# A change to a kernel

A Trainium2 kernel in raw Bass. Each change is traced through the code before it is run; then its result is given, and at the end why.

## The inputs

The reference program's inputs, by name, type and shape:

~~~text
x: float32 [2, 512, 128]
ctx_1024: float32 [2, 32, 128]
mask_BxS2_ik0: int32 [2, 32]
L0_xattn_Wq: float32 [128, 128]
L0_xattn_bq: float32 [128]
L0_xattn_Wk: float32 [128, 128]
L0_xattn_bk: float32 [128]
L0_xattn_Wv: float32 [128, 128]
L0_xattn_bv: float32 [128]
L0_xattn_Wo: float32 [128, 128]
L0_xattn_bo: float32 [128]
L0_ffn_shared_w1: float32 [512, 128]
L0_ffn_shared_b1: float32 [512]
L0_ffn_shared_w2: float32 [128, 512]
L0_ffn_shared_b2: float32 [128]
L0_ffn_router_w: float32 [8, 128]
L0_ffn_router_b: float32 [8]
L0_ffn_spec_w1: float32 [8, 512, 128]
L0_ffn_spec_b1: float32 [8, 512]
L0_ffn_spec_w2: float32 [8, 128, 512]
L0_ffn_spec_b2: float32 [8, 128]
~~~

## The kernel

This version passes the check below. Parts that the changes do not touch are left out, as marked.

~~~python
from contextlib import ExitStack
import concourse.bass as bass
from concourse import mybir
ALU = mybir.AluOpType
ACT = mybir.ActivationFunctionType
F32 = mybir.dt.float32
F32R = mybir.dt.float32r
I32 = mybir.dt.int32
U32 = mybir.dt.uint32
AX_X = mybir.AxisListType.X
P = 128
HEADS, HD = 16, 8
NEG = -1e30
EPS = 1e-5
C_WK, C_WV, C_WQ, C_WO = 0, P, 2 * P, 3 * P
C_CTX = 4 * P
HALF = 3
PLAIN = 1
def xattn_moe_kernel(nc, x, params, rows, mask, experts, out):
    B, S, D = x.shape
    KEYS = mask.shape[1] // B
    HK = HEADS * KEYS
    T = S // P
    NT = B * T
    NE = experts.shape[0]
    R = NE - 1
    F = experts.shape[2] // 2
    FC = F // P
    HC = HK // P
    HG = P // KEYS
    VC = HG * (HD + 1)
    SCALE = float(HD) ** -0.5
    C_CTX4 = C_CTX + B * KEYS
    C_BQ = C_CTX4 + B * P
    C_BK = C_BQ + 1
    C_WR = C_BQ + 2
    C_B1 = C_WR + R
    C_B2 = C_B1 + NE * FC
    R_BO, R_BR, R_BV = 0, P, P + R
    LAST = NE - 1
    assert params.shape[1] == C_B2 + NE and S == 512 and D == P and HK == 512
    assert B == 2 and HALF % 2 == 1 and (LAST - HALF - 1) % 2 == 0
    combt_dram = nc.dram_tensor("combt_scratch", [R, B, S], F32, kind="Internal").ap()
    def slot(e):
        return e % 2 if e else 2
    with ExitStack() as ctx:
        def sb(name, shape, dt=F32):
            return ctx.enter_context(nc.sbuf_tensor(name, shape, dt))
        def sem(name):
            return ctx.enter_context(nc.semaphore(name))
        par = sb("par", [P, C_B2 + NE])
        rowb = sb("rowb", [P, rows.shape[1]])
        maskb = sb("maskb", [P, B * KEYS], I32)
        ident = sb("ident", [P, P])
        headmask = sb("headmask", [P, HEADS, KEYS])
        groupmask = sb("groupmask", [P, HG])
        iota8 = sb("iota8", [P, R])
        neghalf = sb("neghalf", [P, T])
# ... lines 59 to 74 left out
        kbd_lo = sb("kbd_lo", [P, B, HEADS, KEYS], F32R)
        vb = sb("vb", [P, B, P])
        groupany = sb("groupany", [P, B, HG])
        vaug = sb("vaug", [P, B, HC, HG, HD + 1])
        isvalid = sb("isvalid", [P, B * KEYS])
        anyvalid = sb("anyvalid", [P, B])
        maskrow = sb("maskrow", [1, B, HK], F32R)
        ones_r = sb("ones_r", [1, P], F32R)
# ... lines 83 to 116 left out
        ps = [ctx.enter_context(nc.psum_tensor(f"ps{i}", [P, 1024], F32)) for i in range(4)]
        def bank(i):
            return ps[i // 2][:, 512 * (i % 2):512 * (i % 2) + 512]
        QP = ((0, (0, 1), 5, 1), (0, (2, 3), 0, 2), (1, (0, 1, 2, 3), 0, 1))
        SB = (3, 4)
        TB = 5
        NB = (0, 4)
        MB = (6, 7, 2)
        O_, OT_, Y_ = slice(0, HC * VC), slice(256, 384), slice(384, 512)
        DB = (2, 3, 2, 6, 7, 5)
        BB = ((2, 3), (6, 7))
        params_in, biases_in, rows_in, mask_in = (
            sem("params_in"), sem("biases_in"), sem("rows_in"), sem("mask_in"))
        x_in = [sem(f"x_in{b}") for b in range(B)]
        ident_ready, headmask_ready, groupmask_ready, neghalf_ready, iota_ready, ones_ready = (
            sem("ident_ready"), sem("headmask_ready"), sem("groupmask_ready"), sem("neghalf_ready"),
            sem("iota_ready"), sem("ones_ready"))
        xb_ready = sem("xb_ready")
        k_psum, v_psum, k_ready, khi_ready, klo_ready, kbd_ready = (
            sem("k_psum"), sem("v_psum"), sem("k_ready"), sem("khi_ready"), sem("klo_ready"), sem("kbd_ready"))
        valid_ready, any_ready, maskrow_ready = sem("valid_ready"), sem("any_ready"), sem("maskrow_ready")
        groupany_ready, vb_ready, vaug_ready = sem("groupany_ready"), sem("vb_ready"), sem("vaug_ready")
        wr_hi_ready, wr_ready = sem("wr_hi_ready"), sem("wr_ready")
        st_done = [sem(f"ln{k}_stats") for k in range(2)]
# ... lines 141 to 171 left out
        def columns(n):
            return slice(QP[n][1][0] * P, (QP[n][1][-1] + 1) * P)
        HALVE = (slice(0, S // 2), slice(S // 2, S))
        def unit(e):
            return e + HALF
        def hidden_bank(u, f):
            return bank(f if u == 2 * HALF - 1 else f % 2)
        def scaled_after(e, b):
            return 2 * (HALF - 1) + 2 * (e - HALF) + b + 1
        HALVES = [(e, b) for b in range(B) for e in range(HALF)]
        SCALED = {(e, b): b * (HALF - 1) + e for e, b in HALVES}
        block = ctx.enter_context(nc.Block())
        @block.sync
        def _(sp):
            sp.dma_start(xin[:, 0], x[0].rearrange("(p t) d -> p t d", t=T)).then_inc(x_in[0], 16)
            sp.dma_start(xin[:, 1], x[1].rearrange("(p t) d -> p t d", t=T)).then_inc(x_in[1], 16)
            def load_weights(e, s):
                sp.dma_start(wst[:, s], experts[e]).then_inc(w_in[s], 16)
            def load_comb(e, s):
                sp.dma_start(combb[:, s], combt_dram[e - 1].partition_broadcast(P)).then_inc(comb_in[s], 16)
            for e in range(HALF):
                load_weights(e, slot(e))
            sp.dma_start(par[:, C_B1:C_B2 + NE], params[:, C_B1:C_B2 + NE]).then_inc(biases_in, 16)
            for b in range(B):
                if b == 1:
                    for e in (HALF, HALF + 1):
                        sp.wait_ge(wlo_done[1], e - 1)
                        if PLAIN > e - 2:
                            sp.wait_ge(down_done, FC * (e - 1))
                        load_weights(e, e % 2)
                sp.wait_ge(combt_ready, b + 1)
                sp.dma_start(combt_dram[:, b], combt[:, b]).then_inc(combt_stored[b], 16)
                sp.wait_ge(combt_stored[b], 16)
                for e in range(1, HALF):
                    sp.dma_start(combb[:, e % 2, b],
                                 combt_dram[e - 1, b:b + 1].partition_broadcast(P)).then_inc(half_comb_in[e, b], 16)
            sp.wait_ge(scaled_done, SCALED[HALF - 2, 1])
            load_comb(HALF, 1)
            with sp.Fori(0, (LAST - HALF - 1) // 2) as i:
                e = i * 2 + HALF
                for j in range(2):
                    sp.wait_ge(wlo_done[1], e + j + 1)
                    load_weights(e + j + 2, 1 - j)
                    sp.wait_ge(scaled_done, scaled_after(e + j - 1, 1))
                    load_comb(e + j + 1, j)
            for b in range(B):
                sp.wait_ge(fin_done, T * (b + 1))
                sp.dma_start(out[b].rearrange("(p t) d -> p t d", t=T), fin[:, b]).then_inc(out_stored, 16)
            sp.wait_ge(out_stored, 16 * B)
        @block.gpsimd
        def _(pool):
            pool.memset(ident[:], 0.0).then_inc(ident_ready, 1)
            pool.memset(neghalf[:], -0.5).then_inc(neghalf_ready, 1)
            pool.memset(headmask[:], 1.0).then_inc(headmask_ready, 1)
            pool.memset(groupmask[:], 1.0).then_inc(groupmask_ready, 1)
            def keep(tile, ready, n, base, pattern, channel):
                pool.wait_ge(ready, n)
                pool.affine_select(out=tile, in_=tile, compare_op=ALU.is_ge, fill=0.0, base=base,
                                   pattern=pattern, channel_multiplier=channel).then_inc(ready, 1)
            pool.wait_ge(ident_ready, 1)
            pool.affine_select(out=ident[:], in_=ident[:], compare_op=ALU.not_equal, fill=1.0, base=0,
                               pattern=[[-1, P]], channel_multiplier=1).then_inc(ident_ready, 1)
            keep(headmask[:], headmask_ready, 1, 0, [[-HD, HEADS], [0, KEYS]], 1)
            keep(headmask[:], headmask_ready, 2, HD - 1, [[HD, HEADS], [0, KEYS]], -1)
            keep(groupmask[:], groupmask_ready, 1, 0, [[-KEYS, HG]], 1)
            keep(groupmask[:], groupmask_ready, 2, KEYS - 1, [[KEYS, HG]], -1)
            pool.iota(iota8[:], pattern=[[1, R]], base=0, channel_multiplier=0,
                      allow_small_or_imprecise_dtypes=True).then_inc(iota_ready, 1)
            def rstd_of(k, b):
                pool.wait_ge(ve_done[k], b + 1)
                pool.tensor_tensor(rstd[:, k, b], vareps[:, k, b], neghalf[:], ALU.pow).then_inc(rs_done[k], 1)
            def block_k(b):
                for part, source in ((kbd_hi, k_hi), (kbd_lo, k_lo)):
                    pool.tensor_tensor(part[:, b], headmask[:],
                                       source[:, b * KEYS:(b + 1) * KEYS].unsqueeze(1)
                                       .broadcast_to([P, HEADS, KEYS]), ALU.mult).then_inc(kbd_ready, 1)
            def mask_row(b):
                pool.tensor_scalar(maskrow[:, b].rearrange("p (h k) -> p h k", h=HEADS),
                                   isvalid[0:1, b * KEYS:(b + 1) * KEYS].unsqueeze(1)
                                   .broadcast_to([1, HEADS, KEYS]),
                                   -NEG, NEG, ALU.mult, ALU.add).then_inc(maskrow_ready, 1)
            def add_bo(b):
                pool.wait_ge(rows_in, 16)
                pool.wait_ge(x_in[b], 16)
                pool.tensor_tensor(xb[:, b], xin[:, b],
                                   rowb[:, R_BO:R_BO + P].unsqueeze(1).broadcast_to([P, T, P]),
                                   ALU.add).then_inc(xb_ready, 1)
            def split_w_lo(e, s, n):
                part = slice(n * F, (n + 1) * F)
                pool.wait_ge(whi_done[n], e + 1)
                pool.tensor_tensor(w_lo[s][:, part], wst[:, s, part], w_hi[s][:, part].bitcast(F32),
                                   ALU.subtract).then_inc(wlo_done[n], 1)
            def accumulate(b, n, before):
                pool.wait_ge(scaled_done, n)
                if before is not None:
                    pool.wait_ge(acc_done, before)
                pool.tensor_tensor(acc[:, b], acc[:, b], scaled[:, b], ALU.add).then_inc(acc_done, 1)
            pool.wait_ge(neghalf_ready, 1)
            rstd_of(0, 0)
# ... lines 271 to 288 left out
            for e, b in HALVES:
# ... lines 290 to 293 left out
                if e:
                    accumulate(b, SCALED[e, b], SCALED[e, b] - 1 if e > 1 else None)
                if (e, b) == (HALF - 2, B - 1):
                    split_w_lo(HALF, 1, 1)
# ... lines 298 to 309 left out
        def _(act):
            act.dma_start(par[:, 0:C_B1], params[:, 0:C_B1]).then_inc(params_in, 16)
            act.dma_start(rowb[:], rows.partition_broadcast(P)).then_inc(rows_in, 16)
            act.dma_start(maskb[:], mask.partition_broadcast(P)).then_inc(mask_in, 16)
            def copy_xt0(n):
                b, tiles, norm_bank, _ = QP[n]
                act.wait_ge(tr_done[0], n + 1)
                act.activation(xt0[:, b, columns(n)], bank(norm_bank)[:, columns(n)], ACT.Copy).then_inc(xt0_done, 1)
            def q_high(n):
                b, tiles, _, q_bank = QP[n]
                act.wait_ge(q_psum, n + 1)
                act.activation(q_hi[:, b, columns(n)], bank(q_bank)[:, columns(n)], ACT.Identity,
                               bias=par[:, C_BQ:C_BQ + 1]).then_inc(qhi_done, 1)
            def exp(i):
                act.wait_ge(shift_done, i + 1)
                act.activation(probs[:, i % T], probs[:, i % T], ACT.Exp).then_inc(exp_done, 1)
                if i == NT - 1:
                    act.wait_ge(neghalf_ready, 1)
                    act.activation(gelu_warm[:], neghalf[:], ACT.Gelu_apprx_tanh)
            def copy_probt(i):
                act.wait_ge(ptr_done, i + 1)
                if i >= 2:
                    act.wait_ge(o_done, i - 1)
                act.activation(probt[:, i % 2], bank(TB), ACT.Copy).then_inc(probt_done, 1)
            def copy_ont(i):
                act.wait_ge(ot_done, i + 1)
                if i >= 2:
                    act.wait_ge(y_done, i - 1)
                act.activation(ont[:, i % 2], bank(MB[i % 3])[:, OT_], ACT.Copy).then_inc(ont_done, 1)
            def xt_high(b):
                act.wait_ge(tr_done[1], b + 1)
                act.activation(xt_hi[:, b], bank(NB[b]), ACT.Copy).then_inc(xhi_done, 1)
            def router_tanh(b):
                act.wait_ge(gap_ready, b + 1)
                act.activation(tanhgap[:, b], gap[:, b], ACT.Tanh, scale=0.5).then_inc(tanh_ready, 1)
            def copy_combt(b):
                act.wait_ge(combt_psum, b + 1)
                act.activation(combt[:, b], bank(TB)[0:R], ACT.Copy).then_inc(combt_ready, 1)
            def gelu_half(u, f):
                e, b = HALVES[u]
# ... lines 350 to 360 left out
                        act.wait_ge(down_done, FC * (u - 1) + f + 1)
                    act.activation(h_hi[:, f, dst], src, ACT.Gelu_apprx_tanh, bias=b1).then_inc(hhi_done, 1)
            def take_b1(e, s):
                act.activation(b1cur[:, s], par[:, bass.ds(C_B1 + e * FC, FC)], ACT.Copy).then_inc(b1_ready, 1)
            def gelu(e, s, f):
                src = ps[f % 2][:]
                b1 = b1cur[:, s, f:f + 1]
                act.wait_ge(b1_ready, e - HALF + 1)
                act.wait_ge(up_done, FC * unit(e) + f + 1)
                act.wait_ge(hlo_done, FC * (unit(e) - 1 - PLAIN) + f + 1)
                act.activation(h_full[:, f], src, ACT.Gelu_apprx_tanh, bias=b1).then_inc(gelu_done, 1)
                act.wait_ge(down_done, FC * (unit(e) - 1) + f + 1)
                act.activation(h_hi[:, f], src, ACT.Gelu_apprx_tanh, bias=b1).then_inc(hhi_done, 1)
            copy_xt0(0)
            copy_xt0(1)
            q_high(0)
            q_high(1)
            def attention_step(s):
                if 3 <= s < NT + 3:
                    copy_ont(s - 3)
                if 1 <= s <= NT:
                    copy_probt(s - 1)
                if s == 2:
                    q_high(2)
                if s < NT:
                    exp(s)
                if s == 0:
                    copy_xt0(2)
            for s in range(T + 5):
                attention_step(s)
            xt_high(0)
            attention_step(T + 5)
            act.wait_ge(biases_in, 16)
            for u in range(2 * HALF):
                for f in range(FC):
                    gelu_half(u, f)
                    if (u, f) == (0, 0):
                        attention_step(T + 6)
                    if (u, f) == (0, 1):
                        router_tanh(0)
                    if (u, f) == (0, 3):
                        copy_combt(0)
                    if (u, f) == (1, 1):
                        xt_high(1)
                    if (u, f) == (2, 2):
                        router_tanh(1)
                    if (u, f) == (3, 1):
                        copy_combt(1)
            take_b1(HALF, 1)
            for f in range(FC):
                gelu(HALF, 1, f)
            take_b1(HALF + 1, 0)
            with act.Fori(0, (LAST - HALF - 1) // 2) as i:
                e = i * 2 + HALF
                for j in range(2):
                    for f in range(FC):
                        gelu(e + j + 1, j, f)
                    take_b1(e + j + 2, 1 - j)
            for f in range(FC):
                gelu(LAST, 0, f)
            for b in range(B):
                act.wait_ge(last_down, b + 1)
                for h in range(2):
                    act.activation(lastt[:, b, HALVE[h]], bank(4 + b)[:, HALVE[h]], ACT.Identity,
                                   bias=par[:, C_B2 + LAST:C_B2 + LAST + 1]).then_inc(lastt_done, 1)
        @block.vector
        def _(dve):
            dve.memset(ones_r[:].bitcast(F32), 1.0).then_inc(ones_ready, 1)
            def tile_stats(k, b, t, src):
                dve.bn_stats(stats[:, t], src[:, b, t]).then_inc(st_done[k], 1)
            def tile_meanvar(k, b, t):
                dve.wait_ge(st_done[k], T * b + t + 1)
                dve.bn_aggr(mv[:, k, b, t], stats[:, t]).then_inc(mv_done[k], 1)
            def var_eps(k, b):
                dve.wait_ge(mv_done[k], T * (b + 1))
                dve.tensor_scalar(vareps[:, k, b], mv[:, k, b, :, 1], EPS, None, ALU.add).then_inc(ve_done[k], 1)
            def norm(k, b, src):
                dve.wait_ge(rs_done[k], b + 1)
                for t in range(T):
                    dve.tensor_scalar(xn[:, b, t], src[:, b, t], mv[:, k, b, t, 0:1], rstd[:, k, b, t:t + 1],
                                      ALU.subtract, ALU.mult).then_inc(xn_done[k], 1)
            def heads(ap):
                return ap.rearrange("p (h k) -> p h k", h=HEADS)
            def q_low(n):
                b, tiles, _, q_bank = QP[n]
                dve.wait_ge(qhi_done, n + 1)
                dve.scalar_tensor_tensor(out=q_lo[:, b, columns(n)], in0=bank(q_bank)[:, columns(n)],
                                         scalar=par[:, C_BQ:C_BQ + 1], in1=q_hi[:, b, columns(n)].bitcast(F32),
                                         op0=ALU.add, op1=ALU.subtract).then_inc(qlo_done, 1)
            def shift(i):
                sc = heads(bank(SB[i % 2]))
                dve.wait_ge(scores_done, i + 1)
                dve.tensor_reduce(rowmax[:, i % 2], sc, AX_X, ALU.max).then_inc(max_done, 1)
                dve.wait_ge(max_done, i + 1)
                if i >= T:
                    dve.wait_ge(ptr_done, i - T + 1)
                dve.tensor_tensor(heads(probs[:, i % T]), sc,
                                  rowmax[:, i % 2].unsqueeze(2).broadcast_to([P, HEADS, KEYS]),
                                  ALU.subtract).then_inc(shift_done, 1)
            def normalise(i):
                o = bank(MB[i % 3])[:, O_].rearrange("p (h c) -> p h c", h=HEADS)
                dve.wait_ge(o_done, i + 1)
                dve.reciprocal(rrow[:, i % 2], o[:, :, HD]).then_inc(recip_done, 1)
                dve.wait_ge(recip_done, i + 1)
                if i >= 2:
                    dve.wait_ge(ot_done, i - 1)
                dve.tensor_tensor(on[:, i % 2].rearrange("p (h d) -> p h d", h=HEADS), o[:, :, 0:HD],
                                  rrow[:, i % 2].unsqueeze(2).broadcast_to([P, HEADS, HD]),
                                  ALU.mult).then_inc(on_done, 1)
            def residual(i):
                dve.wait_ge(y_done, i + 1)
                dve.wait_ge(xb_ready, i // T + 1)
                dve.tensor_tensor(x2[:, i // T, i % T], bank(MB[i % 3])[:, Y_], xb[:, i // T, i % T],
                                  ALU.add).then_inc(x2_done, 1)
            def xt_low(b):
                dve.wait_ge(xhi_done, b + 1)
                dve.tensor_tensor(xt_lo[:, b], bank(NB[b]), xt_hi[:, b].bitcast(F32),
                                  ALU.subtract).then_inc(xlo_done, 1)
            def split_w_hi(e, s, n):
                part = slice(n * F, (n + 1) * F)
                if isinstance(e, int) and e < HALF:
                    dve.wait_ge(w_in[s], 16)
                else:
                    dve.wait_ge(w_in[s], e * 8 + (8 if s == 1 else 0))
                    dve.wait_ge((up_done, down_done)[n], FC * (e + 2))
                dve.tensor_copy(w_hi[s][:, part], wst[:, s, part]).then_inc(whi_done[n], 1)
            def route_top(b):
                dve.wait_ge(logit_psum, b + 1)
                lg = bank(TB)[:, 0:2 * T * R].rearrange("p (t e) -> p t e", t=T)
                dve.tensor_tensor(loghi[:, b], lg[:, :, 0:R],
                                  rowb[:, R_BR:R_BR + R].unsqueeze(1).broadcast_to([P, T, R]),
                                  ALU.add).then_inc(loghi_ready, 1)
                dve.wait_ge(loghi_ready, b + 1)
                dve.tensor_tensor(logits[:, b], lg[:, :, R:2 * R], loghi[:, b], ALU.add).then_inc(logit_ready, 1)
                dve.wait_ge(logit_ready, b + 1)
                for t in range(T):
                    dve.max(top8[:, b, t], logits[:, b, t]).then_inc(top_ready, 1)
                dve.wait_ge(top_ready, T * (b + 1))
                dve.tensor_tensor(gap[:, b], top8[:, b, :, 1], top8[:, b, :, 0], ALU.subtract).then_inc(gap_ready, 1)
                for t in range(T):
                    dve.max_index(idx8[:, b, t], top8[:, b, t], logits[:, b, t]).then_inc(idx_ready, 1)
            def route_weights(b):
# ... lines 503 to 505 left out
                for n, sign in enumerate((-0.5, 0.5)):
                    dve.tensor_scalar(w12[:, b, :, n], tanhgap[:, b], sign, 0.5, ALU.mult,
                                      ALU.add).then_inc(w12_ready, 1)
                dve.wait_ge(idxf_ready, b + 1)
                dve.tensor_tensor(hot[:, b],
                                  iota8[:].unsqueeze(1).unsqueeze(1).broadcast_to([P, T, 2, R]),
                                  idxf[:, b].unsqueeze(3).broadcast_to([P, T, 2, R]),
                                  ALU.is_equal).then_inc(hot_ready, 1)
                dve.wait_ge(w12_ready, 2 * (b + 1))
                dve.wait_ge(hot_ready, b + 1)
                dve.tensor_tensor(hotw[:, b], hot[:, b], w12[:, b].unsqueeze(3).broadcast_to([P, T, 2, R]),
                                  ALU.mult).then_inc(hotw_ready, 1)
                dve.wait_ge(hotw_ready, b + 1)
                dve.tensor_tensor(comb[:, b], hotw[:, b, :, 0], hotw[:, b, :, 1], ALU.add).then_inc(comb_ready, 1)
            dve.wait_ge(x_in[0], 16)
            for t in range(T):
                tile_stats(0, 0, t, xin)
            for t in range(T):
                tile_meanvar(0, 0, t)
            var_eps(0, 0)
            dve.wait_ge(k_psum, 1)
            dve.tensor_scalar(k_full[:], bank(MB[1])[:, 0:B * KEYS], par[:, C_BK:C_BK + 1], SCALE,
                              ALU.add, ALU.mult).then_inc(k_ready, 1)
            dve.wait_ge(k_ready, 1)
            dve.tensor_copy(k_hi[:].bitcast(F32R), k_full[:]).then_inc(khi_ready, 1)
            dve.wait_ge(khi_ready, 1)
            dve.tensor_tensor(k_lo[:], k_full[:], k_hi[:], ALU.subtract).then_inc(klo_ready, 1)
            norm(0, 0, xin)
            dve.wait_ge(x_in[1], 16)
            for t in range(T):
                tile_stats(0, 1, t, xin)
            for t in range(T):
                tile_meanvar(0, 1, t)
            var_eps(0, 1)
            dve.wait_ge(mask_in, 16)
            dve.tensor_scalar(isvalid[:], maskb[:], 0.0, None, ALU.not_equal).then_inc(valid_ready, 1)
            dve.wait_ge(valid_ready, 1)
            dve.tensor_reduce(anyvalid[:], isvalid[:].rearrange("p (b k) -> p b k", b=B), AX_X,
                              ALU.max).then_inc(any_ready, 1)
            split_w_hi(0, slot(0), 0)
            q_low(0)
            q_low(1)
            dve.wait_ge(v_psum, 1)
            dve.wait_ge(rows_in, 16)
            for b in range(B):
                dve.tensor_tensor(vb[:, b], bank(MB[0])[:, b * P:(b + 1) * P], rowb[:, R_BV:R_BV + P],
                                  ALU.add).then_inc(vb_ready, 1)
            dve.wait_ge(groupmask_ready, 3)
            dve.wait_ge(any_ready, 1)
            for b in range(B):
                dve.tensor_scalar(groupany[:, b], groupmask[:], anyvalid[:, b:b + 1], None,
                                  ALU.mult).then_inc(groupany_ready, 1)
            for b in range(B):
                dve.tensor_copy(vaug[:, b, :, :, HD],
                                groupmask[:].unsqueeze(1).broadcast_to([P, HC, HG])).then_inc(vaug_ready, 1)
            dve.wait_ge(vb_ready, B)
            dve.wait_ge(groupany_ready, B)
            for b in range(B):
                for c in range(HC):
                    dve.tensor_tensor(vaug[:, b, c, :, 0:HD],
                                      vb[:, b, c * HG * HD:(c + 1) * HG * HD].rearrange("p (h d) -> p h d", h=HG),
                                      groupany[:, b].unsqueeze(2).broadcast_to([P, HG, HD]),
                                      ALU.mult).then_inc(vaug_ready, 1)
            def attention_step(s):
                if s >= 4:
                    b, t = divmod(s - 4, T)
                    dve.wait_ge(x2_done, s - 3)
                    tile_stats(1, b, t, x2)
                    if t == T - 1:
                        tile_meanvar(1, b, t)
                        var_eps(1, b)
                if s < NT:
                    shift(s)
                if s == 2:
                    q_low(2)
                if s >= 4 and t < T - 1:
                    tile_meanvar(1, b, t)
                if s == T + 3:
                    norm(1, 0, x2)
                if 2 <= s < NT + 2:
                    normalise(s - 2)
                if 3 <= s < NT + 3:
                    residual(s - 3)
            for s in range(T + 5):
                attention_step(s)
                if s == 0:
                    norm(0, 1, xin)
                if s in (2, 3):
                    split_w_hi(s - 1, slot(s - 1), 0)
# ... lines 595 to 610 left out
            def start_sum(b, u):
                dve.wait_ge(down_done, FC * (u + 1))
                dve.tensor_scalar(acc[:, b], bank(DB[u]), par[:, C_B2:C_B2 + 1], None,
                                  ALU.add).then_inc(acc_init, 1)
            def weigh_half(u):
                e, b = HALVES[u]
                dve.wait_ge(down_done, FC * (u + 1))
                dve.wait_ge(half_comb_in[e, b], 16)
                if e > 1:
                    dve.wait_ge(acc_done, SCALED[e, b] - 1)
                dve.scalar_tensor_tensor(out=scaled[:, b], in0=bank(DB[u]), scalar=par[:, C_B2 + e:C_B2 + e + 1],
                                         in1=combb[:, e % 2, b], op0=ALU.add, op1=ALU.mult).then_inc(scaled_done, 1)
            def h_low_half(u, f):
                dst = slice(HALVES[u][1] * S, (HALVES[u][1] + 1) * S)
                dve.wait_ge(gelu_done, FC * u + f + 1)
                dve.wait_ge(hhi_done, FC * (u - PLAIN) + f + 1)
                dve.tensor_tensor(h_lo[:, f, dst], h_full[:, f, dst], h_hi[:, f, dst].bitcast(F32),
                                  ALU.subtract).then_inc(hlo_done, 1)
            for u in range(PLAIN, 2 * HALF):
                for f in range(FC):
                    if f == FC - 1 and u > 0:
                        if HALVES[u - 1][0]:
                            weigh_half(u - 1)
                        else:
                            start_sum(HALVES[u - 1][1], u - 1)
                    h_low_half(u, f)
                    if (u, f) == (1, 1):
                        xt_low(1)
                    if (u, f) == (2, 1):
                        route_top(1)
                    if (u, f) == (2, 3):
                        route_weights(1)
                    if (u, f) == (2 * HALF - 1, 0):
                        split_w_hi(HALF, 1, 0)
            def h_low(e, f):
                dve.wait_ge(gelu_done, FC * unit(e) + f + 1)
                dve.wait_ge(hhi_done, FC * (unit(e) - PLAIN) + f + 1)
                dve.tensor_tensor(h_lo[:, f], h_full[:, f], h_hi[:, f].bitcast(F32),
                                  ALU.subtract).then_inc(hlo_done, 1)
            def weigh(e, s):
                b2 = par[:, bass.ds(C_B2 + e, 1)]
                dve.wait_ge(down_done, FC * (unit(e) + 1))
                dve.wait_ge(comb_in[s], e * 8 - (8 if s == 1 else 16))
                for b in range(B):
                    dve.wait_ge(acc_done, scaled_after(e - 1, b))
                    dve.scalar_tensor_tensor(out=scaled[:, b], in0=ps[2 + s][:, b * S:(b + 1) * S], scalar=b2,
                                             in1=combb[:, s, b], op0=ALU.add, op1=ALU.mult).then_inc(scaled_done, 1)
            split_w_hi(HALF, 1, 1)
            h_low(HALF, 0)
            split_w_hi(HALF + 1, 0, 0)
            for f in range(1, FC):
                h_low(HALF, f)
            weigh_half(2 * HALF - 1)
            with dve.Fori(0, (LAST - HALF - 1) // 2) as i:
                e = i * 2 + HALF
                for j in range(2):
                    h_low(e + j + 1, 0)
                    split_w_hi(e + j + 2, 1 - j, 0)
                    split_w_hi(e + j + 1, j, 1)
                    for f in range(1, FC):
                        h_low(e + j + 1, f)
                    weigh(e + j, 1 - j)
            h_low(LAST, 0)
            split_w_hi(LAST, 0, 1)
            for f in range(1, FC - 1):
                h_low(LAST, f)
            weigh(LAST - 1, 1)
            h_low(LAST, FC - 1)
            for b in range(B):
                dve.wait_ge(acct_done, b + 1)
                dve.tensor_tensor(base[:, b].rearrange("p t d -> p (t d)"), bank(b),
                                  x2[:, b].rearrange("p t d -> p (t d)"), ALU.add).then_inc(base_done, 1)
            for b in range(B):
                dve.wait_ge(base_done, b + 1)
                for t in range(T):
                    dve.wait_ge(back_done, 2 * b + t // 2 + 1)
                    dve.scalar_tensor_tensor(out=fin[:, b, t], in0=bank(BB[b][t // 2])[:, t * P:(t + 1) * P],
                                             scalar=comb[:, b, t, LAST - 1:LAST], in1=base[:, b, t],
                                             op0=ALU.mult, op1=ALU.add).then_inc(fin_done, 1)
        @block.tensor
        def _(pe):
            def transpose_first(n):
                b, tiles, norm_bank, _ = QP[n]
                if n == 2:
                    pe.wait_ge(xt0_done, 2)
                for t in tiles:
                    pe.wait_ge(xn_done[0], T * b + t + 1)
                    mm = pe.transpose(bank(norm_bank)[:, t * P:(t + 1) * P], xn[:, b, t], ident[:])
                mm.then_inc(tr_done[0], 1)
            def project_q(n):
                b, tiles, _, q_bank = QP[n]
                pe.wait_ge(xt0_done, n + 1)
                if n == 2:
                    pe.wait_ge(qlo_done, 1)
                pe.matmul(bank(q_bank)[:, columns(n)], par[:, C_WQ:C_WQ + P], xt0[:, b, columns(n)],
                          start=True, stop=True).then_inc(q_psum, 1)
            def transpose_second(b):
                for t in range(T):
                    pe.wait_ge(xn_done[1], T * b + t + 1)
                    mm = pe.transpose(bank(NB[b])[:, t * P:(t + 1) * P], xn[:, b, t], ident[:])
                mm.then_inc(tr_done[1], 1)
            def scores(i):
                b, t = divmod(i, T)
                for n, (part_b, tiles, _, _) in enumerate(QP):
                    if (b, t) == (part_b, tiles[0]):
                        pe.wait_ge(qlo_done, n + 1)
                if t == 0:
                    pe.wait_ge(kbd_ready, 2 * (b + 1))
                    pe.wait_ge(maskrow_ready, b + 1)
                if i >= 2:
                    pe.wait_ge(shift_done, i - 1)
                qh, ql = (a[:, b, t * P:(t + 1) * P] for a in (q_hi, q_lo))
                kh, kl = (a[:, b].rearrange("p h k -> p (h k)") for a in (kbd_hi, kbd_lo))
                o = bank(SB[i % 2])
                pe.matmul(o, ones_r[:], maskrow[:, b], start=True, stop=False)
                pe.matmul(o, qh, kl, start=False, stop=False)
                pe.matmul(o, ql, kh, start=False, stop=False)
                pe.matmul(o, qh, kh, start=False, stop=True).then_inc(scores_done, 1)
            def transpose_probs(i):
                pe.wait_ge(exp_done, i + 1)
                if i >= 1:
                    pe.wait_ge(probt_done, i)
                for c in range(HC):
                    mm = pe.transpose(bank(TB)[:, c * P:(c + 1) * P], probs[:, i % T, c * P:(c + 1) * P], ident[:])
                mm.then_inc(ptr_done, 1)
            def attend(i):
                pe.wait_ge(probt_done, i + 1)
                if i == 0:
                    pe.wait_ge(vaug_ready, B + B * HC)
                if i == 2:
                    pe.wait_ge(qlo_done, 2)
                if i > 2:
                    pe.wait_ge(x2_done, i - 2)
                for c in range(HC):
                    mm = pe.matmul(bank(MB[i % 3])[:, c * VC:(c + 1) * VC], probt[:, i % 2, c * P:(c + 1) * P],
                                   vaug[:, i // T, c].rearrange("p h c -> p (h c)"), start=True, stop=True)
                mm.then_inc(o_done, 1)
            def transpose_on(i):
                pe.wait_ge(on_done, i + 1)
                pe.transpose(bank(MB[i % 3])[:, OT_], on[:, i % 2], ident[:]).then_inc(ot_done, 1)
            def project_out(i):
                pe.wait_ge(ont_done, i + 1)
                pe.matmul(bank(MB[i % 3])[:, Y_], ont[:, i % 2], par[:, C_WO:C_WO + P],
                          start=True, stop=True).then_inc(y_done, 1)
            def router(b):
                pe.wait_ge(xlo_done, b + 1)
                pe.wait_ge(probt_done, NT)
                for t in range(T):
                    o = bank(TB)[:, t * 2 * R:(t + 1) * 2 * R]
                    pe.matmul(o, xt_lo[:, b, t * P:(t + 1) * P], wr2[:], start=True, stop=False)
                    mm = pe.matmul(o, xt_hi[:, b, t * P:(t + 1) * P], wr2[:], start=False, stop=True)
                mm.then_inc(logit_psum, 1)
            def transpose_comb(b):
                pe.wait_ge(comb_ready, b + 1)
                for t in range(T):
                    mm = pe.transpose(bank(TB)[0:R, t * P:(t + 1) * P], comb[:, b, t], ident[:])
                mm.then_inc(combt_psum, 1)
            def up_half(u, f):
                e, b = HALVES[u]
                if f == 0:
                    pe.wait_ge(wlo_done[0], e + 1)
                    pe.wait_ge(xlo_done, b + 1)
                n = FC * u + f - 1
                if n > 0 and n <= FC * PLAIN:
                    pe.wait_ge(gelu_done, n)
                elif n > 0:
                    pe.wait_ge(hhi_done, n - FC * PLAIN)
                if u == 2 * HALF - 1 and f == 2:
                    pe.wait_ge(scaled_done, SCALED[HALVES[2]])
                wh, wl = (w[slot(e)][:, f * P:(f + 1) * P] for w in (w_hi, w_lo))
                o = hidden_bank(u, f)
                pe.matmul(o, wl, xt_hi[:, b], start=True, stop=False)
                pe.matmul(o, wh, xt_lo[:, b], start=False, stop=False)
                pe.matmul(o, wh, xt_hi[:, b], start=False, stop=True).then_inc(up_done, 1)
            def down_half(u, f):
                e, b = HALVES[u]
                o = bank(DB[u])
                if f == 0:
                    if u == 0:
                        pe.wait_ge(x2_done, NT - 2)
                    if u == 1:
                        pe.wait_ge(shift_done, NT)
                    if u == 2:
                        pe.wait_ge(acc_init, 1)
                    if u == 3:
                        pe.wait_ge(x2_done, NT - 1)
                    if u == 4:
                        pe.wait_ge(x2_done, NT)
                    if u == 5:
                        pe.wait_ge(combt_ready, B)
                w2 = slice(F + f * P, F + (f + 1) * P)
                dst = slice(b * S, (b + 1) * S)
                first, last = f == 0, f == FC - 1
                if u < PLAIN:
                    pe.wait_ge(gelu_done, FC * u + f + 1)
                    pe.matmul(o, wst[:, slot(e), w2], h_full[:, f, dst], start=first,
                              stop=last).then_inc(down_done, 1)
                else:
                    pe.wait_ge(wlo_done[1], e + 1)
                    pe.wait_ge(hlo_done, FC * (u - PLAIN) + f + 1)
                    pe.matmul(o, w_lo[slot(e)][:, w2], h_hi[:, f, dst], start=first, stop=False)
                    pe.matmul(o, w_hi[slot(e)][:, w2], h_lo[:, f, dst], start=False, stop=False)
                    pe.matmul(o, w_hi[slot(e)][:, w2], h_hi[:, f, dst], start=False,
                              stop=last).then_inc(down_done, 1)
            def up(e, s, f):
                if f == 0:
                    pe.wait_ge(wlo_done[0], e + 1)
                pe.wait_ge(hhi_done, FC * (unit(e) - PLAIN) + (f - 1))
                wh, wl = (w[s][:, f * P:(f + 1) * P] for w in (w_hi, w_lo))
                for b in range(B):
                    o = ps[f % 2][:, b * S:(b + 1) * S]
                    pe.matmul(o, wl, xt_hi[:, b], start=True, stop=False)
                    pe.matmul(o, wh, xt_lo[:, b], start=False, stop=False)
                    mm = pe.matmul(o, wh, xt_hi[:, b], start=False, stop=True)
                mm.then_inc(up_done, 1)
            def down(e, s, f):
                if f == 0:
                    pe.wait_ge(scaled_done, scaled_after(e - 2, 1))
                    pe.wait_ge(wlo_done[1], e + 1)
                pe.wait_ge(hlo_done, FC * (unit(e) - PLAIN) + f + 1)
                wh, wl = (w[s][:, F + f * P:F + (f + 1) * P] for w in (w_hi, w_lo))
                for b in range(B):
                    o = ps[2 + s][:, b * S:(b + 1) * S]
                    hh, hl = (h[:, f, b * S:(b + 1) * S] for h in (h_hi, h_lo))
                    pe.matmul(o, wl, hh, start=(f == 0), stop=False)
                    pe.matmul(o, wh, hl, start=False, stop=False)
                    mm = pe.matmul(o, wh, hh, start=False, stop=(f == FC - 1))
                mm.then_inc(down_done, 1)
            pe.wait_ge(params_in, 16)
            pe.matmul(bank(MB[1])[:, 0:B * KEYS], par[:, C_WK:C_WK + P],
                      par[:, C_CTX:C_CTX + B * KEYS], start=True, stop=True).then_inc(k_psum, 1)
            for b in range(B):
                mm = pe.matmul(bank(MB[0])[:, b * P:(b + 1) * P], par[:, C_CTX4 + b * P:C_CTX4 + (b + 1) * P],
                               par[:, C_WV:C_WV + P], start=True, stop=True)
            mm.then_inc(v_psum, 1)
            pe.wait_ge(ident_ready, 2)
            transpose_first(0)
            transpose_first(1)
            project_q(0)
            project_q(1)
            pe.wait_ge(ones_ready, 1)
            scores(0)
            def attention_step(s):
                if s + 1 < NT:
                    scores(s + 1)
                if 3 <= s < NT + 3:
                    project_out(s - 3)
                if 1 <= s <= NT:
                    attend(s - 1)
                if 2 <= s < NT + 2:
                    transpose_on(s - 2)
                if s < NT:
                    transpose_probs(s)
            for s in range(T + 4):
                attention_step(s)
                if s == 0:
                    transpose_first(2)
                if s == 1:
                    project_q(2)
            transpose_second(0)
            attention_step(T + 4)
            up_half(0, 0)
            attention_step(T + 5)
            up_half(0, 1)
            attention_step(T + 6)
            pe.wait_ge(wr_ready, 1)
            router(0)
            up_half(0, 2)
            up_half(0, 3)
            for u in range(1, 2 * HALF):
                for f in range(FC):
                    if (u, f) == (1, 1):
                        transpose_comb(0)
                    if (u, f) == (1, 1):
                        pe.wait_ge(shift_done, NT)
                        transpose_second(1)
                    if (u, f) == (2, 1):
                        pe.wait_ge(combt_ready, 1)
                        router(1)
                    if (u, f) == (3, 1):
                        transpose_comb(1)
                    up_half(u, f)
                    down_half(u - 1, f)
            for f in range(FC):
                up(HALF, 1, f)
                down_half(2 * HALF - 1, f)
            pe.wait_ge(scaled_done, SCALED[HALF - 2, 1])
            with pe.Fori(0, (LAST - HALF - 1) // 2) as i:
                e = i * 2 + HALF
                for j in range(2):
                    for f in range(FC):
                        up(e + j + 1, j, f)
                        down(e + j, 1 - j, f)
            for f in range(FC):
                up(LAST, 0, f)
                down(LAST - 1, 1, f)
            def down_last(f, b):
                pe.wait_ge(hlo_done, FC * (unit(LAST) - PLAIN) + f + 1)
                w2 = slice(F + f * P, F + (f + 1) * P)
                hh, hl = (h[:, f, b * S:(b + 1) * S] for h in (h_hi, h_lo))
                pe.matmul(bank(4 + b), w_lo[0][:, w2], hh, start=(f == 0), stop=False)
                pe.matmul(bank(4 + b), w_hi[0][:, w2], hl, start=False, stop=False)
                return pe.matmul(bank(4 + b), w_hi[0][:, w2], hh, start=False, stop=(f == FC - 1))
            def transpose_acc(b):
                pe.wait_ge(hhi_done, FC * (unit(LAST) + 1 - PLAIN))
                pe.wait_ge(acc_done, scaled_after(LAST - 1, b))
                for t in range(T):
                    mm = pe.transpose(bank(b)[:, t * P:(t + 1) * P], acc[:, b, t * P:(t + 1) * P], ident[:])
                mm.then_inc(acct_done, 1)
            def transpose_last(b):
                for t in range(T):
                    pe.wait_ge(lastt_done, 2 * b + t // 2 + 1)
                    mm = pe.transpose(bank(BB[b][t // 2])[:, t * P:(t + 1) * P],
                                      lastt[:, b, t * P:(t + 1) * P], ident[:])
                    if t % 2:
                        mm.then_inc(back_done, 1)
# ... lines 927 to 941 left out
_OUT = (2, 512, 128)
def kernel(**inputs):
# ... lines 944 to 950 left out
    batches, keys, width = ctx.shape
    w1 = np.concatenate([a[m + "shared_w1"][None], a[m + "spec_w1"]])
    w2 = np.concatenate([a[m + "shared_w2"][None], a[m + "spec_w2"]])
    b1 = np.concatenate([a[m + "shared_b1"][None], a[m + "spec_b1"]])
    b2 = np.concatenate([a[m + "shared_b2"][None], a[m + "spec_b2"]])
    experts, hidden, _ = w1.shape
    chunks = hidden // width
    w1t = w1.transpose(0, 2, 1)
    w2t = w2.transpose(0, 2, 1).reshape(experts, chunks, width, width).transpose(0, 2, 1, 3)
    arrays = {
        "x": x,
        "params": np.concatenate([
            a[n + "Wk"].T, a[n + "Wv"].T, a[n + "Wq"].T, a[n + "Wo"].T, ctx.reshape(batches * keys, width).T,
            np.tile(ctx, (1, width // keys, 1)).reshape(batches * width, width).T,
            a[n + "bq"][:, None], a[n + "bk"][:, None], a[m + "router_w"].T,
            b1.reshape(experts * chunks, width).T, b2.T], axis=1),
        "rows": np.concatenate([a[n + "bo"], a[m + "router_b"], a[n + "bv"]])[None],
        "mask": a["mask_BxS2_ik0"].reshape(1, batches * keys),
        "experts": np.concatenate([w1t, w2t.reshape(experts, width, hidden)], axis=2),
# ... lines 970 to 972 left out
    for name, value in arrays.items():
        value = np.ascontiguousarray(value)
        feeds[f"in_{name}"] = value
        args.append(nc.dram_tensor(f"in_{name}", value.shape, mybir.dt.from_np(value.dtype),
                                   kind="ExternalInput").ap())
    args.append(nc.dram_tensor("out", _OUT, F32, kind="ExternalOutput").ap())
# ... lines 979 to 982 left out
~~~

## The check

Each version is built for the chip and then run in the instruction-level simulator with its race detector on. The run must end, and the outputs must be finite and agree with the reference within bounds. A version can fail by a data race, a semaphore race, a deadlock, NaN or inf, wrong values, a read of memory that it has not written, or a refusal by the build. The simulator fills memory that was never written with NaN and refuses most reads of bytes that still belong to an earlier tile. The race detector takes semaphore waits and drains, with what follows from them, as order. Queue order serves between TensorE's matmuls and transposes, except in the row-tile case below; on another engine it does not order a compute instruction's write after an earlier compute instruction's read, whatever the distance. It also counts as data races, when nothing orders them, two engines on one PSUM bank and 32-partition quadrant, reads included; two matmuls from different row tiles of one tiling mode into one bank and quadrant; and two Pool instructions in which different Q7 cores both read or both write the same 16 partitions, the cores being counted from each operand's start partition. A wait on an engine's compute instruction covers its earlier compute instructions. Most reads of SBUF or PSUM bytes last written under another tensor's name are refused, padding included.

## Change 1, to the kernel above

~~~diff
--- before.py
+++ after.py
@@ -384,7 +384,7 @@
                     q_high(2)
                 if s < NT:
                     exp(s)
-                if s == 0:
+                if s == 1:
                     copy_xt0(2)
             for s in range(T + 5):
                 attention_step(s)
@@ -398,13 +398,13 @@
                         attention_step(T + 6)
                     if (u, f) == (0, 1):
                         router_tanh(0)
-                    if (u, f) == (0, 3):
+                    if (u, f) == (1, 0):
                         copy_combt(0)
-                    if (u, f) == (1, 1):
+                    if (u, f) == (1, 2):
                         xt_high(1)
                     if (u, f) == (2, 2):
                         router_tanh(1)
-                    if (u, f) == (3, 1):
+                    if (u, f) == (3, 2):
                         copy_combt(1)
             take_b1(HALF, 1)
             for f in range(FC):
@@ -547,25 +547,21 @@
             q_low(1)
             dve.wait_ge(v_psum, 1)
             dve.wait_ge(rows_in, 16)
-            for b in range(B):
-                dve.tensor_tensor(vb[:, b], bank(MB[0])[:, b * P:(b + 1) * P], rowb[:, R_BV:R_BV + P],
-                                  ALU.add).then_inc(vb_ready, 1)
+            dve.tensor_tensor(vb[:], bank(MB[0])[:, 0:B * P].rearrange("p (b d) -> p b d", b=B),
+                              rowb[:, R_BV:R_BV + P].unsqueeze(1).broadcast_to([P, B, P]), ALU.add).then_inc(vb_ready, 1)
             dve.wait_ge(groupmask_ready, 3)
             dve.wait_ge(any_ready, 1)
+            dve.tensor_tensor(groupany[:], groupmask[:].unsqueeze(1).broadcast_to([P, B, HG]),
+                              anyvalid[:].unsqueeze(2).broadcast_to([P, B, HG]), ALU.mult).then_inc(groupany_ready, 1)
+            dve.tensor_copy(vaug[:, :, :, :, HD].rearrange("p b c g -> p (b c) g"),
+                            groupmask[:].unsqueeze(1).broadcast_to([P, B * HC, HG])).then_inc(vaug_ready, 1)
+            dve.wait_ge(vb_ready, 1)
+            dve.wait_ge(groupany_ready, 1)
             for b in range(B):
-                dve.tensor_scalar(groupany[:, b], groupmask[:], anyvalid[:, b:b + 1], None,
-                                  ALU.mult).then_inc(groupany_ready, 1)
-            for b in range(B):
-                dve.tensor_copy(vaug[:, b, :, :, HD],
-                                groupmask[:].unsqueeze(1).broadcast_to([P, HC, HG])).then_inc(vaug_ready, 1)
-            dve.wait_ge(vb_ready, B)
-            dve.wait_ge(groupany_ready, B)
-            for b in range(B):
-                for c in range(HC):
-                    dve.tensor_tensor(vaug[:, b, c, :, 0:HD],
-                                      vb[:, b, c * HG * HD:(c + 1) * HG * HD].rearrange("p (h d) -> p h d", h=HG),
-                                      groupany[:, b].unsqueeze(2).broadcast_to([P, HG, HD]),
-                                      ALU.mult).then_inc(vaug_ready, 1)
+                dve.tensor_tensor(vaug[:, b, :, :, 0:HD],
+                                  vb[:, b].rearrange("p (c h d) -> p c h d", c=HC, h=HG),
+                                  groupany[:, b].unsqueeze(1).unsqueeze(3).broadcast_to([P, HC, HG, HD]),
+                                  ALU.mult).then_inc(vaug_ready, 1)
             def attention_step(s):
                 if s >= 4:
                     b, t = divmod(s - 4, T)
@@ -634,7 +630,7 @@
                         else:
                             start_sum(HALVES[u - 1][1], u - 1)
                     h_low_half(u, f)
-                    if (u, f) == (1, 1):
+                    if (u, f) == (1, 2):
                         xt_low(1)
                     if (u, f) == (2, 1):
                         route_top(1)
@@ -689,6 +685,9 @@
                                              op0=ALU.mult, op1=ALU.add).then_inc(fin_done, 1)
         @block.tensor
         def _(pe):
+            def keep_clock(n, bank_no):
+                for _ in range(n):
+                    pe.transpose(bank(bank_no)[:, 0:P], ident[:], ident[:])
             def transpose_first(n):
                 b, tiles, norm_bank, _ = QP[n]
                 if n == 2:
@@ -736,7 +735,7 @@
             def attend(i):
                 pe.wait_ge(probt_done, i + 1)
                 if i == 0:
-                    pe.wait_ge(vaug_ready, B + B * HC)
+                    pe.wait_ge(vaug_ready, 1 + B)
                 if i == 2:
                     pe.wait_ge(qlo_done, 2)
                 if i > 2:
@@ -836,6 +835,8 @@
                     pe.matmul(o, wh, hl, start=False, stop=False)
                     mm = pe.matmul(o, wh, hh, start=False, stop=(f == FC - 1))
                 mm.then_inc(down_done, 1)
+            pe.wait_ge(ident_ready, 2)
+            keep_clock(13, SB[0])
             pe.wait_ge(params_in, 16)
             pe.matmul(bank(MB[1])[:, 0:B * KEYS], par[:, C_WK:C_WK + P],
                       par[:, C_CTX:C_CTX + B * KEYS], start=True, stop=True).then_inc(k_psum, 1)
@@ -843,11 +844,13 @@
                 mm = pe.matmul(bank(MB[0])[:, b * P:(b + 1) * P], par[:, C_CTX4 + b * P:C_CTX4 + (b + 1) * P],
                                par[:, C_WV:C_WV + P], start=True, stop=True)
             mm.then_inc(v_psum, 1)
-            pe.wait_ge(ident_ready, 2)
+            keep_clock(4, SB[0])
             transpose_first(0)
             transpose_first(1)
+            keep_clock(3, SB[0])
             project_q(0)
             project_q(1)
+            keep_clock(4, SB[0])
             pe.wait_ge(ones_ready, 1)
             scores(0)
             def attention_step(s):
@@ -857,8 +860,12 @@
                     project_out(s - 3)
                 if 1 <= s <= NT:
                     attend(s - 1)
+                if s == T + 3:
+                    keep_clock(14, QP[0][3])
                 if 2 <= s < NT + 2:
                     transpose_on(s - 2)
+                if s == 0:
+                    keep_clock(10, TB)
                 if s < NT:
                     transpose_probs(s)
             for s in range(T + 4):
@@ -879,18 +886,21 @@
             up_half(0, 3)
             for u in range(1, 2 * HALF):
                 for f in range(FC):
-                    if (u, f) == (1, 1):
+                    if (u, f) == (1, 2):
                         transpose_comb(0)
-                    if (u, f) == (1, 1):
+                    if (u, f) == (1, 3):
                         pe.wait_ge(shift_done, NT)
                         transpose_second(1)
                     if (u, f) == (2, 1):
                         pe.wait_ge(combt_ready, 1)
                         router(1)
-                    if (u, f) == (3, 1):
+                    if (u, f) == (3, 3):
                         transpose_comb(1)
+                    if u == 1:
+                        down_half(u - 1, f)
                     up_half(u, f)
-                    down_half(u - 1, f)
+                    if u > 1:
+                        down_half(u - 1, f)
             for f in range(FC):
                 up(HALF, 1, f)
                 down_half(2 * HALF - 1, f)
~~~

### Trace

**Step 1. The hunks in order.**
- ACT `attention_step`: `copy_xt0(2)` moves from s=0 to s=1 (bank 0, xt0, `tr_done[0]`, `xt0_done`).
- ACT half loop: `copy_combt(0)` moves (0,3)→(1,0), `xt_high(1)` (1,1)→(1,2), `copy_combt(1)` (3,1)→(3,2) (banks 5 and 4).
- DVE: vb, groupany and vaug are built by fewer, wider instructions. `vb_ready`, `groupany_ready` and `vaug_ready` totals change.
- DVE: `xt_low(1)` moves (1,1)→(1,2).
- PE: new `keep_clock` transposes of `ident` into banks 3, 1 and 5, with no semaphore.
- PE: `attend(0)` waits `vaug_ready` 1+B.
- PE: `transpose_comb(0)` moves to (1,2), `transpose_second(1)` to (1,3), `transpose_comb(1)` to (3,3). For u=1, `down_half(0,f)` precedes `up_half(1,f)`.

Constants: KEYS=32, HC=4, HG=4, VC=36, T=4, NT=8. FC is taken as 4 from the indices used.

**Step 2. `copy_xt0(2)` later: does a wait cycle form?** ACT at s=1 runs `copy_probt(0)` (ptr_done 1), `exp(1)` (shift_done 2), then `copy_xt0(2)` (tr_done[0] 3). PE at s=0 has issued `scores(1)` and `transpose_probs(0)`, then `transpose_first(2)`. `shift(1)` needs `scores_done` 2, already issued. PE at s=1 runs `scores(2)`, `attend(0)` and `transpose_probs(1)` (exp_done 2), none of which needs xt0_done 3. `project_q(2)` follows with `xt0_done` 3. ACT at s=2 waits ptr_done 2 and q_psum 3, both issued by PE before its s=2. DVE at s=2 runs `q_low(2)` (qhi_done 3) before `normalise(0)`, and PE's `transpose_on(0)` comes later. The chain has no cycle. The next bank 0 write comes after `project_q(2)`'s wait on xt0_done 3, so the later read is covered.

**Step 3. The vb group: shapes.** `bank(MB[0])[:, 0:B * P]` is bank 6, columns 0..255, as [128,2,128]. The row broadcast and vb have the same shape. PSUM is only one of the two tensor inputs, which VectorE allows. groupany is [128,2,4] from groupmask (steps 0,1) and anyvalid (steps 1,0). The column copy writes `vaug[:, :, :, :, HD]` with steps b 144, c 36, g 9; 144 = 4·36, so `(b c)` merges into 8 runs of step 36, against a source of [128,8,4].

For the product, the output has steps 36, 9, 1 over 4, 4, 8. vb's index c·32+h·8+d equals the old slice `c * HG * HD` plus (h d). groupany has steps 0, 1, 0. Is this third operand too deep? It needs three free dimensions. The Trainium skill's page "DVE: scalar operands, raw-bit mode..." describes the tensor-tensor layout as three 3-D patterns, and the SBUF page keeps partitions apart as one channel count with step and count pairs. Three free dimensions fit.

**Step 4. The vb group: ordering and counts.** vb is written after `v_psum` and `rows_in`. The product waits `vb_ready` 1 and `groupany_ready` 1, each now produced once. groupany waits `groupmask_ready` 3 and `any_ready` 1. Old waits of B would have hung, but both printed waits were changed. `vaug_ready` totals one copy plus two products = 3, and `attend(0)` waits 1+B = 3. The copy touches column 8 and the products columns 0..7, so they are disjoint. Bank 6's first attention write is `attend(0)` itself; its wait covers the vb read, because it covers earlier DVE instructions. The same wait covers bank 7's k read before `attend(1)`. No printed line waits on the old totals.

**Step 5. Early `keep_clock` in bank 3.** Calls of 13, 4, 3 and 4 write bank 3 columns 0..127 before `scores(0)`. `pe.wait_ge(ident_ready, 2)` stands ahead of the first, and ident is complete after memset and affine_select. No other engine touches bank 3 before `scores_done` 1. `scores(0)` opens with `start=True`, which clears the bank's bits and overwrites. TensorE writes land in issue order, and all operands are full 128 rows, so there are no row tiles. Input and PSUM output are both F32.

**Step 6. `keep_clock(10, TB)` at s=0, bank 5.** Does it meet ACT's read of the first normalised transpose? QP[0] uses norm bank 5, read by `copy_xt0(0)`. `project_q(0)` has already executed `pe.wait_ge(xt0_done, n + 1)` = 1, so that read is complete. The next reader is `copy_probt(0)`, which waits ptr_done 1 from a transpose issued after the clock transposes. Ordered.

**Step 7. `keep_clock(14, QP[0][3])` at s=7, bank 1.** Bank 1's last data are `project_q(2)`'s, read by `q_high(2)` and `q_low(2)`. `scores(4)`, issued at s=3, waits `qlo_done` 3. `q_low(2)` itself waited qhi_done 3, so both reads precede. The next producer in bank 1 is `up_half(0,1)`, issued later with `start=True`. No group is open there.

**Step 8. u=1 on PE, by hand.**
- f=0: `down_half(0,0)` waits x2_done 6 and gelu_done 1; `up_half(1,0)` waits gelu_done 3.
- f=1: gelu_done 2, then gelu_done 4.
- f=2: `transpose_comb(0)` waits comb_ready 1; down waits gelu_done 3; up waits hhi_done 1.
- f=3: shift_done 8 and xn_done[1]; down waits gelu_done 4; up waits hhi_done 2.

ACT finishes `gelu_half(1,0)` (up_done 5) and only then blocks in `copy_combt(0)` on combt_psum 1. PE reaches that transpose needing only gelu_done 4. Then hhi_done 1 is already there for `up_half(1,2)`. Part of `gelu_half` is left out; any wait there on down_done f+1 is met earlier than before.

**Step 9. `transpose_second(1)` and its readers.** ACT runs `xt_high(1)` after `gelu_half(1,2)`, which needs up_done 7, issued in PE's (1,2). PE's (1,3) then transposes before `up_half(1,3)`. DVE runs `h_low_half(1,2)` and then `xt_low(1)` on xhi_done 2; `start_sum` comes next with down_done 4. The producer of xn[:,1] is in left-out DVE lines before the u loop, since the loop prints none. Bank 4's shift reads are covered by `shift_done, NT`. `down_half(1,0)` has its own wait of NT for bank 3, so moving the other one exposes nothing.

**Step 10. Router reuse of bank 5.** `transpose_comb(0)` follows comb_ready 1, which follows route_top's reads. `router(1)` at (2,1) waits `combt_ready` 1 and xlo_done 2, both produced by ACT and DVE work from u=1. ACT's `router_tanh(1)` at (2,2) still follows `route_top(1)`.

**Step 11. `transpose_comb(1)` at (3,3).** ACT blocks after `gelu_half(3,2)`. That gelu needs up_done 15 and down_done 11. PE's (3,2) gives both, using hhi_done 9 and hlo_done 7, which DVE's u=2 supplies. PE's (3,3) then waits comb_ready 2 from DVE (2,3), whose `weigh_half(1)` needs only down_done 8. `up_half(3,3)` needs hhi_done 10, present. SP's combt store and the `half_comb_in[1,1]` load start later, but `weigh_half(4)` reads them only at u=5, f=3. `down_half(5,0)` waits combt_ready 2 before taking bank 5. No cycle.

**Step 12. Weighing.** No fault was found. The riskiest new accesses are the `keep_clock` writes into banks 5 and 1, closed by `project_q(0)`'s wait on xt0_done 1 and by `scores(4)`'s wait on qlo_done 3. The remaining risk lies in left-out lines and in the three-dimensional broadcast. The forecast is a pass.

Verdict before the run: it passes the check (chance of passing: 88 in 100).

### Result

The version passed the check.

## Why change 1 passed

A near version failed with a data race:

~~~text
PsumBankConflict: PSUM bank conflict (core 0): PE WRITE(ps3) and the earlier DVE READ(ps3) both use PSUM bank 6, partitions 0-31, and nothing orders them: the earlier instruction is DVE instruction #32 and engine PE is only synchronized with DVE instructions through #30.
Prior Instruction I-699 : DVE TensorTensor wait:S[rows_in]>=16 out=[dt.float32@vb_set:[[256, 128], [1, 256]]] in=[dt.float32@ps3_set:[[1024, 128], [1, 256]], dt.float32@rowb_set+136:[[264, 128], [0, 2], [1, 128]]] op=AluOpType.add  update:S[vb_ready]++1
[cut]
~~~

From that version to this one (the hunks that bear on the fault; 6 others are left out):

~~~diff
--- before.py
+++ after.py
@@ -859,12 +859,12 @@
                 if 3 <= s < NT + 3:
                     project_out(s - 3)
-                if s == 1:
-                    keep_clock(10, MB[0])
                 if 1 <= s <= NT:
                     attend(s - 1)
+                if s == T + 3:
+                    keep_clock(14, QP[0][3])
                 if 2 <= s < NT + 2:
                     transpose_on(s - 2)
                 if s == 0:
-                    keep_clock(14, MB[0])
+                    keep_clock(10, TB)
                 if s < NT:
                     transpose_probs(s)
~~~

The easiest place to break was PSUM bank 6, `MB[0]`. Before the attention steps DVE reads it once, in the merged `dve.tensor_tensor(vb[:], bank(MB[0])...)`. PE may write it again only after something orders that read.

In this version the next PE write there is `attend(0)`, behind `pe.wait_ge(vaug_ready, 1 + B)`. That count is 3: one `tensor_copy` plus two products, all issued after the vb add. By the check's rule, a wait on an engine's compute instruction covers its earlier compute instructions.

The near version had `keep_clock(14, MB[0])` at s == 0 and `keep_clock(10, MB[0])` at s == 1, both before `attend(0)`. The message gives a PE write against DVE instruction #32, whose output is `vb_set`, with PE synchronized only through #30. The likely source of #30 is `q_low(0)`, waited on as `qlo_done` 1 in `scores(0)`; `q_low(1)` and then the vb add follow it.

Here the s == 0 block goes to `TB`, bank 5. Its earlier reader `copy_xt0(0)` is covered by `project_q(0)`'s wait on `xt0_done` 1. The s == T + 3 block in bank 1 is covered by `scores(4)`'s wait on `qlo_done` 3.

The deciding rule, two engines on one bank and quadrant needing order, stands in the check and the message. The Trainium skill's PSUM page agrees.

On a chip. No chip run of this version is shown, and a pass in the simulator leaves that open.

The trace in hindsight. The forecast was right. Step 4 decided it, with steps 6 and 7 for the new writes.

Step 5, "all operands are full 128 rows": false for `scores(0)`, whose first matmul takes `ones_r` and `maskrow`, one partition each.

Step 8, "needing only gelu_done 4": PE also passes `x2_done` 6, `wlo_done[0]` 2, `xlo_done` 1 and `comb_ready` 1.

Step 11, "needs only down_done 8": `weigh_half(1)` also waits `half_comb_in[1, 0]` at 16. There too, "which DVE's u=2 supplies" fits `hlo_done` 7, but `hhi_done` 9 comes from ACT's `gelu_half(3, 0)`.

Steps 8 and 9 leaned on left-out lines: part of `gelu_half` and the writer of `xn[:, 1]`. The pass settles those and the doubt over three free dimensions for this check only.

To carry over. When filler TensorE writes are added to a PSUM bank, find that bank's last reader on another engine and check that a PE wait covering it stands before the filler, not only before the next real matmul.
